# Transformer decoder layer: causal self-attention, memory attention and an MLP

A Trainium2 kernel in raw Bass, and a series of changes to it. Each change is traced through the code, then its result is given.

`schedule` turns cost figures into one list, `plan`, and the tensor, vector, scalar, GpSimd and sync streams each walk it and pick out their own stages. Scores, projections and MLP products rotate through the free PSUM banks, where `open_slot` makes the tensor engine wait until the earlier tile has been emptied. Attention outputs collect in `heads`, apart from the free banks, until the scalar engine drains them to `headsT`, and `norm` transposes them with the identity columns in `used_rows`. Before the plan, six small products (`folded`) build combined weights in banks 0 to 5, and the `fold_out` copies take them to SBUF. All ordering between engines is by explicit semaphores; in the plan their wait values are mostly counted from stage numbers.

## The kernel

This version passes the check below. Parts that the changes do not touch are left out, as marked.

~~~python
import concourse.bass as bass
from concourse import mybir
from contextlib import ExitStack
F32 = mybir.dt.float32
F32R = mybir.dt.float32r
BF16 = mybir.dt.bfloat16
ALU = mybir.AluOpType
ACT = mybir.ActivationFunctionType
AX = mybir.AxisListType
B, T, C = 4, 256, 128
MEM = 512
NH, HS = 16, 8
KVL = QL = 64
NG, HG = 4, 4
P = 128
QT = T // P
KT2 = (MEM + T) // P
PARTS = 3
SLOTS = 6
STRIP = 32
PAIRS = NH // 2
HALF = P // 2
DATA = SLOTS * HS
ROWS = DATA + PARTS
ONES = 1.0019378662109375
SCALE = float(HS) ** -0.5
EPS = 1e-5
NEG = -3.0e38
BANK = 512
FM, FH = 64, 16
FG = FM * FH // P
FS = FM // HG
UNITS = 2 * B
UNIT_ORDER = (0, 1, 2, 3, 4, 5, 6, 7)
ORDER = [(u, g) for u in UNIT_ORDER for g in range(NG)]
STEPS = len(ORDER)
FREE_BANKS = 7
HEADS_BANK = 7
PRING = 8
SPL = 3
ROWBUFS = 4
BLANK_AFTER = (2, 4, 6)
W64 = {"dq": 0, "uqT": 128, "dkv": 256}
W64_COLS = 384
WA = {"uk": 0, "uv": 64, "oT": 128, "ident": 256}
WA_COLS = 384
WB = {"q": 0, "k": 128, "v": 256, "out": 384, "win": 512, "fout": 640, "w1": 768, "w2": 1024, "bin": 1280, "b2": 1281}
WB_COLS = 1284
EITHER = ("v1", "vm", "v2", "x1T", "yT", "x2T", "s", "hid", "g")
SPLIT = ("qk", "m")
MISC = ("shift", "norm", "wo", "mo") + EITHER + SPLIT
MLP = ("x2T", "s", "hid", "g", "mo")
LATE = [(("qk", 0), 0), (("qk", 1), 0), (("v1", 0), 0), (("qk", 2), 0), (("v1", 1), 0),
        (("m", 0), 2), (("vm", 0), 4), (("qk", 3), 6), (("m", 1), 8), (("vm", 1), 10), (("m", 2), 16), (("vm", 2), 17),
        (("m", 3), 20), (("vm", 3), 21)]
LATE_STEP = dict(LATE)
COST = {"start": 9000, "s_ahead": 3000, "t_ahead": 1300, "slack": 60, "lat": 200, "switch": 110, "load": 90,
        "window": 0, "borrow": 400, "gap": 350, "fill": 115, "filled": 0.6, "pv_soon": 300, "pv_few": 1, "pv_left": 3, "pv_hold": 400,
        "p_misc": 0.0, "p_late": 1.0, "p_mlp": 4.0, "p_behind": 0.5, "p_pv": 2.5, "p_pv_on": 1.0, "p_row": 0.5, "p_switch": 0.3}
PE_COST = {"pv": 430, "pv_half": 225, "shift": 120, "norm": 1050, "x1T": 220, "yT": 220, "x2T": 220, "qk": 880,
           "m": 880, "v1": 900, "vm": 900, "v2": 450, "wo": 450, "s": 430, "hid": 440, "g": 900, "mo": 450}
ACT_COST = {"T512": 525, "T256": 290, "shift": 370, "drain": 390, "x1T": 330, "yT": 330, "x2T": 330, "qk": 530, "m": 530,
            "v1": 540, "vm": 540, "v2": 340, "s": 400, "g": 400, "hid": 530, "rows": 900}
DVE_COST = {"S512": 610, "S384": 480, "comb": 200, "norm": 700, "x1T": 400, "yT": 400, "x2T": 400, "qk": 660, "m": 660,
            "v1": 650, "vm": 650, "v2": 410, "s": 420, "g": 420, "hid": 610, "ln1": 1300, "wo": 1300, "mo": 1300, "apply": 700,
            "low": 900}
POOL_COST = {"hilo": 1100, "causal": 680, "rstd": 1250, "after": 950, "low": 1700}
SP_COST = {"put_qk": 1800, "put_m": 1400, "take_qk": 900, "take_m": 900, "put_lands": 2300, "take_lands": 2300, "rows": 900,
           "rows_land": 2200}
def unit(t):
    return ORDER[t][0]
def group(t):
    return ORDER[t][1]
def kind(t):
    return 1 if unit(t) < B else 2
def s_units(t):
    own = [("own", j, 0) for j in range(HG)]
    return own if kind(t) == 1 else [("mem", 2 * a + r, qt) for a in range(2) for qt in range(QT) for r in range(2)] + own
def key_tiles(t):
    return (0, 1) if kind(t) == 1 else (0, 1, 4, 5, 2, 3)
def own_tile(t, k):
    kt = key_tiles(t)[k] - (0 if kind(t) == 1 else MEM // P)
    return kt if kt >= 0 else None
def masked_before(s):
    return s_units(s[1])[s[2]][0] == "own" if s[0] == "S" else kind(s[1]) == 1
def masked_after(t, k):
    return kind(t) == 2 and own_tile(t, k) is not None
def rows_on_act(t):
    return kind(t) == 1
def low_on_dve(s):
    return s == ("qk", 0)
def mode_of(s):
    return {"S": "tiles", "T": "tiles", "pv": "columns", "shift": "columns", "hid": "strips", "g": "columns"}.get(s[0], "whole")
def half_of(s):
    return s_units(s[1])[s[2]][1] % 2 if s[0] == "S" else s[3]
def score_cols(s):
    if s[0] == "S":
        return (P + T + T, 3) if masked_before(s) else (MEM, 1)
    cols = 2 * (T if own_tile(s[1], s[2]) != 1 else P)
    return (cols + T, 3) if masked_before(s) else (cols, 2)
def schedule():
    plan, done, on_act = [], {}, set()
    free = {"pe": COST["start"], "act": COST["start"] - 500, "dve": COST["start"] - 200, "pool": COST["start"], "sp": 0}
    free_at = [0] * FREE_BANKS
    holder = [None] * FREE_BANKS
    half_free = [0, 0]
    slot_of, before = {}, {}
    NEVER = float("inf")
    chain = []
    pv_order, t_order, spl_order = [], [], []
    mode = ["whole"]
    def run(engine, ready, cost):
        free[engine] = max(free[engine], ready) + cost
        return free[engine]
    def when(*stages):
        return max((done.get(s, NEVER) for s in stages), default=0)
    def pe_start(s, r):
        if mode_of(s) != mode[0]:
            return max(max(half_free) + COST["switch"], free["pe"] + COST["switch"], r)
        return max(half_free[half_of(s)] if s[0] in ("S", "T") else max(half_free), free["pe"], r)
    def run_pe(s, r, cost):
        now = pe_start(s, r)
        if mode_of(s) != mode[0]:
            now += COST["load"]
            mode[0] = mode_of(s)
        half_free[:] = [now + cost] * 2
        free["pe"] = now + (cost if mode[0] != "tiles" else 30)
        return now + cost
# ... lines 129 to 159 left out
    def slot_for(s, start):
        k = min(range(FREE_BANKS), key=lambda k: (max(free_at[k], start), free_at[k]))
        return k, max(start, free_at[k])
    def start_of(s, r=None):
        r = ready(s) if r is None else r
        if r == NEVER:
            return r
        start = pe_start(s, r)
        return start if s[0] == "pv" else slot_for(s, start)[1]
    def take_slot(s, start):
        k, start = slot_for(s, start)
        slot_of[s], before[s] = k, holder[k]
        holder[k] = s
        free_at[k] = NEVER
        return start
# ... lines 175 to 191 left out
    def emit(s):
# ... lines 193 to 257 left out
        elif what == "apply":
            done[s] = run("dve", r, DVE_COST["apply"]) + 60
            if s[1] != "mo":
                run("pool", done[s], POOL_COST["after"])
                chain.append(("x1T" if s[1] == "ln1" else "x2T", s[2]))
    def fill(gap):
        k = min(range(FREE_BANKS), key=lambda k: (free_at[k], -k))
        n = int(min(gap, 4000) * COST["filled"] // COST["fill"])
        if free_at[k] <= free["pe"] and n:
            plan.append(("warm", n, k, holder[k]))
            mode[0] = "whole"
            free["pe"] += n * COST["fill"] + COST["switch"]
    def spl_free():
        n = len(spl_order) - SPL
        return [("put",) + spl_order[n]] if n >= 0 else []
    def y_free(u):
        at = UNIT_ORDER.index(u) - 2
        return [("yT", UNIT_ORDER[at] - B)] if at >= 0 and UNIT_ORDER[at] >= B else []
# ... lines 276 to 292 left out
    while maxima or exps or pvs or chain:
# ... lines 294 to 306 left out
        if pvs:
            waiting_tiles = len(t_order) - len(pv_order)
            ready_tiles = sum(1 for s in pvs[:PRING] if done.get(("probs",) + s[1:], NEVER) <= now + COST["pv_soon"])
            rank = COST["p_behind" if waiting_tiles >= PRING - COST["pv_left"] else "p_pv_on" if mode[0] == "columns" else "p_pv"]
            start = start_of(pvs[0])
            if mode[0] != "columns" and ready_tiles < COST["pv_few"] and pvs[COST["pv_few"]:] and start < NEVER:
# ... lines 313 to 338 left out
def decoder_layer(nc, x_rows, xT, ctxT, w64, wa, wb, biases, out):
    ctx = ExitStack()
    with ctx:
        def sb(name, shape, dt=F32):
            return ctx.enter_context(nc.sbuf_tensor(name, shape, dt))
        def sem(name):
            return ctx.enter_context(nc.semaphore(name))
# ... lines 346 to 354 left out
        neg = sb("neg", [P, HG, 2, P], BF16)
        negT = sb("negT", [P, HG, 2, P], BF16)
        minus_half = sb("minus_half", [P, QT])
        bias_sb = sb("bias_sb", [P, 2 * C])
        x_sb = sb("x_sb", [P, B * QT, C])
        xT_sb = sb("xT_sb", [P, B * T])
        ctxT_sb = sb("ctxT_sb", [P, B * MEM])
        qk = sb("qk", [P, B, PAIRS, 2, T], BF16)
        km = sb("km", [P, B, PAIRS, MEM], BF16)
        v1 = sb("v1", [P, B * QT, NH, HS + 1])
        v2 = sb("v2", [P, B, KT2, NH, HS + 1])
        spl = sb("spl", [P, SPL, 2 * PARTS, T], BF16)
        left = sb("left", [P, SPL, BANK])
        probs = sb("probs", [P, PRING, 2, BANK])
        pm1 = sb("pm1", [P, 2, HG, 6])
        pm2 = sb("pm2", [P, 2, HG, 6])
        maxima = sb("maxima", [P, ROWBUFS, QT, HG])
        max_left = sb("max_left", [P, ROWBUFS, QT, HG])
        max_s = sb("max_s", [P, ROWBUFS, QT, 2, PARTS, 2], BF16)
        shift_rows = sb("shift_rows", [PARTS * HG, ROWBUFS, T], BF16)
        headsT = sb("headsT", [P, 2 * NG, T])
        rsum = sb("rsum", [P, 2, QT, NH])
        y = sb("y", [P, 2, QT, C])
        res = sb("res", [P, QT, C])
        stats = sb("stats", [P, QT, 6])
        moments = sb("moments", [P, QT, 2])
        vpe = sb("vpe", [P, QT])
        rstd = sb("rstd", [P, QT])
        x1b = sb("x1b", [P, B, QT, C])
        x1T = sb("x1T", [P, 2, T])
        x1 = x_sb.rearrange("p (b q) c -> p b q c", b=B)
        yT, x2T, s_sb, g_sb = (xT_sb[:, n * T:(n + 1) * T] for n in range(4))
        hid = ctxT_sb.rearrange("p (f t) -> p f t", f=FG)
        scr_qk = nc.dram_tensor("scr_qk", [UNITS, P, SLOTS, 2, T], BF16, kind="Internal").ap()
        scr_m = nc.dram_tensor("scr_m", [B, P, SLOTS, MEM], BF16, kind="Internal").ap()
        psum = ctx.enter_context(nc.psum_tensor("psum", [P, 8 * BANK], F32))
        def bank(n, banks=1):
            return psum[:, n * BANK:(n + banks) * BANK]
        heads = bank(HEADS_BANK)
        w64_in, wa_in, wb_in, bias_in = (sem(n) for n in ("w64_in", "wa_in", "wb_in", "bias_in"))
        x_in, xT_in, xT_rest_in, ctxT_in = sem("x_in"), sem("xT_in"), sem("xT_rest_in"), sem("ctxT_in")
        warm_ready, const_v, neg_zero, neg_ready, ident_ready, unit_ready, pm_ready, heads_zero = (
            sem(n) for n in ("warm_ready", "const_v", "neg_zero", "neg_ready", "ident_ready", "unit_ready", "pm_ready", "heads_zero"))
        qk_ones, km_ones = [sem(f"qk_ones{u}") for u in range(B)], sem("km_ones")
        fold_ready, fold_act, fold_dve = sem("fold_ready"), sem("fold_act"), sem("fold_dve")
        s_ready, t_ready, act_misc_ready, dve_misc_ready = (
            sem(n) for n in ("s_ready", "t_ready", "act_misc_ready", "dve_misc_ready"))
        reduced, exp_done, act_misc_done, dve_misc_done = (
            sem(n) for n in ("reduced", "exp_done", "act_misc_done", "dve_misc_done"))
        combined, max_step, max_split = sem("combined"), sem("max_step"), sem("max_split")
        rows_in = [sem(f"rows_in{g}") for g in range(NG)]
        causal_done, pv_done, drained = sem("causal_done"), sem("pv_done"), sem("drained")
        split_ready, split_high, split_left = sem("split_ready"), sem("split_high"), sem("split_left")
        split_mid = [sem(f"split_mid{n}") for n in range(UNITS + B)]
# ... lines 409 to 417 left out
        def numbered(stages):
            return {s: n for n, s in enumerate(stages)}
# ... lines 420 to 437 left out
        def misc_ready(s):
            if s in split_no:
                return split_ready, split_no[s] + 1
            return (act_misc_ready, act_no[s] + 1) if s in act_no else (dve_misc_ready, dve_no[s] + 1)
        def emptied(s):
            if s[0] == "S":
                return reduced, s_no[s] + 1
            if s[0] == "T":
                return exp_done, t_no[s] + 1
            if s in split_no:
                return split_left, split_no[s] + 1
            return (act_misc_done, act_no[s] + 1) if s in act_no else (dve_misc_done, dve_no[s] + 1)
        def rows_landed(t):
            return 32 * sum(1 for x in range(t + 1) if group(x) == group(t))
        def put_size(i):
            return 16 * (4 if splits[i][0] == "qk" else 3)
        def bank_of(s):
            return bank(bank_of_stage[s])
        def parts_of(s):
            tile = spl[:, split_no[s] % SPL, :, :]
            if s[0] == "m":
                third = tile.rearrange("p (n k) t -> p n (k t)", n=PARTS)
                return third[:, 2, :], third[:, 1, :], third[:, 0, :]
            return tile[:, 0::5, :], tile[:, 2:4, :], (tile[:, 4, :], tile[:, 1, :])
        def own_blocks(m):
            return m[:, 0:3 * P].rearrange("p (n c) -> p n c", n=3)
        def copy_out(s, m):
            what, n = s[0], s[1]
            if what == "x1T":
                return x1T[:, n % 2, :], m[:, 0:T]
            if what in ("yT", "x2T"):
                return {"yT": yT, "x2T": x2T}[what], m[:, 0:T]
            dst = {"v1": v1[:, 4 * n:4 * n + 4] if n < 2 else None, "vm": v2[:, n, 0:4], "v2": v2[:, n, 4:6]}[what]
            cols = dst.shape[1] * P
            return dst.rearrange("p n h d -> p (n h) d")[:, :, 0:HS], m[:, 0:cols].rearrange("p (n d) -> p n d", d=HS)
        def strip(tile, j, rows):
            return tile[STRIP * j:STRIP * j + rows]
        def half(tile, r, rows):
            return tile[HALF * r:HALF * r + rows]
        def wb1(name):
            return wb_sb[:, WB[name]:WB[name] + 1]
        block = ctx.enter_context(nc.Block())
        def ones_under(engine, keys):
            return engine.memset(keys.bitcast(F32), ONES)
        def send_rows(engine, t):
            g = group(t)
            for r in range(2):
                rows = PARTS * 2
                dst = qk[HALF * r + DATA:HALF * r + ROWS, unit(t) % B, 2 * g:2 * g + 2, 0, :]
                engine.dma_start(dst, shift_rows[rows * r:rows * (r + 1), t % ROWBUFS, :]).then_inc(rows_in[g], 16)
        def low_parts(engine, s):
            i = split_no[s]
            rest = left[:, i % SPL, :]
            _, mid, low = parts_of(s)
            if s[0] == "m":
                engine.tensor_copy(mid, rest).then_inc(split_mid[i], 1)
            else:
                engine.tensor_copy(mid, rest.rearrange("p (n t) -> p n t", n=2)).then_inc(split_mid[i], 1)
            return rest, mid, low
        @block.sync
        def _(sp):
            sp.dma_start(w64_sb[:, :], w64).then_inc(w64_in, 16)
            sp.dma_start(wa_sb[:, :], wa).then_inc(wa_in, 16)
            sp.wait_ge(wa_in, 16)
            sp.dma_start(xT_sb[:, T:], xT[:, T:]).then_inc(xT_rest_in, 16)
            sp.dma_start(wb_sb[:, :], wb).then_inc(wb_in, 16)
            for s in plan:
                if s[0] == "rows" and not rows_on_act(s[1]):
                    sem_, value = emptied(("shift", s[1]))
                    sp.wait_ge(sem_, value)
                    send_rows(sp, s[1])
                elif s[0] == "put":
                    what, n = s[1], s[2]
                    i = split_no[(what, n)]
                    sp.wait_ge(split_done[i], 1)
                    parts = spl[:, i % SPL, :, :]
                    if what == "qk":
                        scr = scr_qk[n]
                        sp.dma_start(scr[:, 0:3, :, :], parts).then_inc(put_done[i], 16)
                        sp.dma_start(scr[:, 3:5, 0, :], parts[:, 0:4:2, :]).then_inc(put_done[i], 16)
                        sp.dma_start(scr[:, 3:5, 1, :], parts[:, 3:6:2, :]).then_inc(put_done[i], 16)
                        sp.dma_start(scr[:, 5, :, :], parts[:, 0::5, :]).then_inc(put_done[i], 16)
                    else:
                        scr, third = scr_m[n], parts.rearrange("p (n k) t -> p n (k t)", n=PARTS)
                        sp.dma_start(scr[:, 0:3, :], third).then_inc(put_done[i], 16)
                        sp.dma_start(scr[:, 3:5, :], third[:, 1:3, :]).then_inc(put_done[i], 16)
                        sp.dma_start(scr[:, 5, :], third[:, 2, :]).then_inc(put_done[i], 16)
                    if i == 0:
                        sp.dma_start(ctxT_sb[:, :], ctxT).then_inc(ctxT_in, 16)
                        sp.dma_start(x_sb[:, :, :], x_rows.rearrange("(n p) c -> p n c", p=P)).then_inc(x_in, 16)
                        sp.dma_start(bias_sb[:, :], biases.to_broadcast([P, 2 * C])).then_inc(bias_in, 16)
                elif s[0] == "take":
                    what, n = s[1], s[2]
                    i = split_no[(what, n)]
                    sp.wait_ge(put_done[i], put_size(i))
                    if what == "qk":
                        sp.wait_ge(qk_ones[n % B], 1)
                        src = scr_qk[n].rearrange("(p r d) s a t -> r (d s) p (a t)", p=PAIRS, r=2)
                        for r in range(2):
                            dst = half(qk[:, n % B], r, DATA).rearrange("k p a t -> k p (a t)")
                            sp.dma_start(dst, src[r]).then_inc(qk_in[n], 16)
                    else:
                        sp.wait_ge(km_ones, n + 1)
                        src = scr_m[n].rearrange("(p r d) s t -> r (d s) p t", p=PAIRS, r=2)
                        for r in range(2):
                            sp.dma_start(half(km[:, n], r, DATA), src[r]).then_inc(m_in[n], 16)
                elif s[0] == "apply" and s[1] == "mo":
                    b = s[2]
                    sp.wait_ge(x3_ready, order_of["mo"][("mo", b)] + 1)
                    sp.dma_start(out[b].rearrange("(n p) c -> p n c", p=P), x1[:, b, :, :]).then_inc(stored[b], 16)
            for b in range(B):
                sp.wait_ge(stored[b], 16)
        @block.gpsimd
        def _(pool):
            def ones_under_memory(b):
                ones_under(nc.gpsimd, km[:, b]).then_inc(km_ones, 1)
            nc.gpsimd.memset(neg[:, :, :, :], 0.0).then_inc(neg_zero, 1)
            nc.gpsimd.memset(negT[:, :, :, :], 0.0).then_inc(neg_zero, 1)
            pool.wait_ge(neg_zero, 2)
            for r in range(2):
                rows = half(neg, r, STRIP)
                nc.gpsimd.affine_select(out=rows, in_=rows, compare_op=ALU.is_ge, fill=NEG, base=0,
                                        pattern=[[STRIP, HG], [0, 2], [-1, P]], channel_multiplier=1).then_inc(neg_ready, 1)
                pool.wait_ge(neg_ready, r + 1)
            for r in range(2):
                rows = half(negT, r, STRIP)
                nc.gpsimd.affine_select(out=rows, in_=rows, compare_op=ALU.is_ge, fill=NEG, base=0,
                                        pattern=[[-STRIP, HG], [0, 2], [1, P]], channel_multiplier=-1).then_inc(neg_ready, 1)
                pool.wait_ge(neg_ready, r + 3)
            nc.gpsimd.memset(pm1[:, :, :, :], NEG).then_inc(pm_ready, 1)
            nc.gpsimd.memset(pm2[:, :, :, :], NEG).then_inc(pm_ready, 1)
            ones_under(nc.gpsimd, qk[:, 2, :, 1, :]).then_inc(qk_ones[2], 1)
            nc.gpsimd.memset(v1[:, :, :, HS], 1.0).then_inc(const_v, 1)
            nc.gpsimd.memset(v2[:, :, :, :, HS], 1.0).then_inc(const_v, 1)
            nc.gpsimd.memset(minus_half[:, :], -0.5).then_inc(const_v, 1)
            ones_under_memory(0)
            ones_under(nc.gpsimd, qk[:, 3, :, 1, :]).then_inc(qk_ones[3], 1)
            steps = 0
            for s in plan:
                if s[0] == "S" and s == last_of_step[s[1]]:
                    t = s[1]
                    n = step_no[t]
                    pool.wait_ge(combined, n + 1)
                    if n >= ROWBUFS:
                        x = [x for x in step_no if step_no[x] == n - ROWBUFS][0]
                        sem_, value = misc_ready(("shift", x))
                        pool.wait_ge(sem_, value)
                    full = maxima[:, t % ROWBUFS].rearrange("p q (r a) -> p q r a", r=2)
                    rest = max_left[:, t % ROWBUFS].rearrange("p q (r a) -> p q r a", r=2)
                    high, mid, low = (max_s[:, t % ROWBUFS, :, :, k, :] for k in range(PARTS))
                    nc.gpsimd.tensor_copy(high, full).then_inc(max_step, 1)
                    pool.wait_ge(max_step, 3 * n + 1)
                    nc.gpsimd.tensor_sub(rest, full, high).then_inc(max_step, 1)
                    pool.wait_ge(max_step, 3 * n + 2)
                    nc.gpsimd.tensor_copy(mid, rest).then_inc(max_step, 1)
                    pool.wait_ge(max_step, 3 * n + 3)
                    nc.gpsimd.tensor_sub(low, rest, mid).then_inc(max_split, 1)
                    if n in BLANK_AFTER:
                        ones_under_memory(1 + BLANK_AFTER.index(n))
                elif s in causal_no:
                    t, k = s[1], s[2]
                    tile = probs[:, tile_no[(t, k)] % PRING]
                    pool.wait_ge(exp_done, t_no[s] + 1)
                    cols = P if own_tile(t, k) else T
                    tile = tile[:, :, 0:2 * cols].rearrange("p r (a q) -> p r a q", a=2)[:, :, :, 0:P]
                    nc.gpsimd.affine_select(out=tile, in_=tile, compare_op=ALU.is_ge, fill=0.0, base=0,
                                            pattern=[[0, 2], [0, 2], [1, P]], channel_multiplier=-1).then_inc(causal_done, 1)
                elif s in split_no and not low_on_dve(s):
                    i = split_no[s]
                    pool.wait_ge(split_left, i + 1)
                    rest, mid, low = low_parts(nc.gpsimd, s)
                    pool.wait_ge(split_mid[i], 1)
                    if s[0] == "m":
                        nc.gpsimd.tensor_sub(low, rest, mid).then_inc(split_done[i], 1)
                    else:
                        nc.gpsimd.tensor_sub(low[0], rest[:, 0:T], mid[:, 0, :])
                        nc.gpsimd.tensor_sub(low[1], rest[:, T:], mid[:, 1, :]).then_inc(split_done[i], 1)
                elif s in ln_no:
                    n = ln_no[s]
                    pool.wait_ge(var_ready, n + 1)
                    nc.gpsimd.tensor_scalar_add(vpe[:, :], moments[:, :, 1], EPS).then_inc(pool_step, 1)
                    steps += 1
                    pool.wait_ge(pool_step, steps)
                    nc.gpsimd.tensor_tensor(rstd[:, :], vpe[:, :], minus_half[:, :], ALU.pow).then_inc(rstd_ready, 1)
                elif s[0] == "apply" and s[1] != "mo":
                    kind_, b = s[1], s[2]
                    pool.wait_ge(bias_in, 16)
                    pool.wait_ge(x1_ready if kind_ == "ln1" else x2_ready, order_of[kind_][(kind_, b)] + 1)
                    bias = bias_sb[:, 0:C] if kind_ == "ln1" else bias_sb[:, C:2 * C]
                    for i in range(QT):
                        last = nc.gpsimd.tensor_add(x1b[:, b, i, :], x1[:, b, i, :], bias)
                    last.then_inc(x1b_ready if kind_ == "ln1" else x2b_ready, 1)
        @block.scalar
        def _(act):
            act.dma_start(xT_sb[:, 0:T], xT[:, 0:T]).then_inc(xT_in, 16)
            def fold_out(n, dst):
                act.wait_ge(fold_ready, n + 1)
                nc.scalar.activation(dst, bank(n)[:, 0:P], ACT.Copy).then_inc(fold_act, 1)
            fold_out(1, w1[:, 0, :])
            fold_out(4, w1[:, 1, :])
            fold_out(5, w1[:, 2, :])
            for s in plan:
                what = s[0]
                if what == "T":
                    t, k, r = s[1:]
                    ring = tile_no[(t, k)]
                    act.wait_ge(t_ready, t_no[s] + 1)
                    if ring >= PRING:
                        act.wait_ge(pv_done, ring - PRING + 1)
                    cols = T if own_tile(t, k) == 1 else BANK
                    nc.scalar.activation(probs[:, ring % PRING, r, 0:cols], bank_of(s)[:, 0:cols], ACT.Exp,
                                         scale=SCALE).then_inc(exp_done, 1)
                elif what == "drain":
                    t = s[1]
                    act.wait_ge(pv_done, pv_no[("pv", t, len(key_tiles(t)) - 1)] + 1)
                    if t >= 2 * NG:
                        sem_, value = misc_ready(("norm", unit(t - 2 * NG)))
                        act.wait_ge(sem_, value)
                    nc.scalar.activation(headsT[:, t % (2 * NG), :], heads[:, 0:T], ACT.Copy).then_inc(drained, 1)
                elif s in split_no:
                    i = split_no[s]
                    act.wait_ge(split_ready, i + 1)
                    if i >= SPL:
                        act.wait_ge(put_done[i - SPL], put_size(i - SPL))
                    m = bank_of(s) if what == "m" else bank_of(s).rearrange("p (n t) -> p n t", n=2)
                    nc.scalar.activation(parts_of(s)[0], m, ACT.Copy).then_inc(split_high, 1)
                elif what == "rows" and rows_on_act(s[1]):
                    sem_, value = emptied(("shift", s[1]))
                    act.wait_ge(sem_, value)
                    send_rows(act, s[1])
                elif s in act_no:
                    act.wait_ge(act_misc_ready, act_no[s] + 1)
                    m = bank_of(s)
                    if what == "shift":
                        t = s[1]
                        if t >= ROWBUFS:
                            act.wait_ge(rows_in[group(t - ROWBUFS)], rows_landed(t - ROWBUFS))
                        last = nc.scalar.activation(shift_rows[:, t % ROWBUFS, :], m[0:PARTS * HG, 0:T], ACT.Copy, scale=-1.0)
                    elif what == "hid":
                        last = nc.scalar.activation(hid[:, 2 * s[2]:2 * s[2] + 2, :].rearrange("p f t -> p (f t)"), m, ACT.Relu)
                    elif what in ("s", "g"):
                        last = nc.scalar.activation(s_sb if what == "s" else g_sb, m[:, 0:T], ACT.Identity,
                                                    bias=wb1("bin" if what == "s" else "b2"))
                    else:
                        dst, src = copy_out(s, m)
                        last = nc.scalar.activation(dst, src, ACT.Copy)
                    last.then_inc(act_misc_done, 1)
        @block.vector
        def _(dve):
            steps = [0]
            def link(ins):
                steps[0] += 1
                ins.then_inc(vec_step, 1)
                dve.wait_ge(vec_step, steps[0])
            def fold_out(n, dst):
                dve.wait_ge(fold_ready, n + 1)
                nc.vector.tensor_copy(dst, bank(n)[0:dst.shape[0], 0:P]).then_inc(fold_dve, 1)
            nc.vector.memset(warm[:, :], 0.0).then_inc(warm_ready, 1)
            nc.vector.memset(heads[:, 0:T], 0.0).then_inc(heads_zero, 1)
            nc.vector.memset(unit_b[:, :], 0.0).then_inc(unit_ready, 1)
            fold_out(0, fold[:, 0, :])
            fold_out(2, fold[0:KVL, 1, :])
            fold_out(3, fold[0:KVL, 2, :])
            ones_under(nc.vector, qk[:, 0, :, 1, :]).then_inc(qk_ones[0], 1)
            dve.wait_ge(wa_in, 16)
            dve.wait_ge(unit_ready, 1)
            ident = wa_sb[:, WA["ident"]:WA["ident"] + P]
            nc.vector.tensor_copy(ident_b[:, :], ident).then_inc(ident_ready, 1)
            for r in range(2):
                nc.vector.tensor_copy(half(unit_b, r, STRIP), half(ident, r, STRIP)[:, HALF * r:HALF * r + STRIP]).then_inc(ident_ready, 1)
            ones_under(nc.vector, qk[:, 1, :, 1, :]).then_inc(qk_ones[1], 1)
            def res_free(s):
                if ln_no[s]:
                    last = norms[ln_no[s] - 1]
                    dve.wait_ge({"ln1": x1_ready, "wo": x2_ready, "mo": x3_ready}[last[0]], order_of[last[0]][last] + 1)
            def row_moments():
                for i in range(QT):
                    last = nc.vector.bn_stats(stats[:, i, :], res[:, i, :])
                link(last)
                for i in range(QT):
                    last = nc.vector.bn_aggr(moments[:, i, :], stats[:, i, :])
                last.then_inc(var_ready, 1)
            for s in plan:
                what = s[0]
                if what == "S":
# ... lines 723 to 731 left out
                    if src == "mem":
                        nc.vector.tensor_reduce(pm[:, place, 1 + 4 * qt:2 + 4 * qt], m, axis=AX.X, op=ALU.max).then_inc(reduced, 1)
                    else:
                        nc.vector.tensor_reduce(pm[:, place, 2:5], own_blocks(m), axis=AX.X, op=ALU.max).then_inc(reduced, 1)
                    if s == last_of_step[t]:
                        if step_no[t] >= ROWBUFS:
# ... lines 738 to 742 left out
                elif s in split_no:
# ... lines 744 to 747 left out
                    if what == "qk":
                        rest, m = (x.rearrange("p (n t) -> p n t", n=2) for x in (rest, m))
                    nc.vector.tensor_sub(rest, m, high).then_inc(split_left, 1)
                    if low_on_dve(s):
                        dve.wait_ge(split_left, i + 1)
                        rest, mid, low = low_parts(nc.vector, s)
                        dve.wait_ge(split_mid[i], 1)
                        nc.vector.tensor_sub(low[0], rest[:, 0:T], mid[:, 0, :])
                        nc.vector.tensor_sub(low[1], rest[:, T:], mid[:, 1, :]).then_inc(split_done[i], 1)
                elif what == "ln1":
                    b = s[1]
# ... lines 759 to 771 left out
                elif s in dve_no:
                    dve.wait_ge(dve_misc_ready, dve_no[s] + 1)
                    m = bank_of(s)
                    if what == "norm":
# ... lines 776 to 779 left out
                        dst = y[:, u % 2, :, :].rearrange("p i (h d) -> p i h d", h=NH)
                        nc.vector.tensor_tensor(dst, o[:, :, :, 0:HS], sums, ALU.mult).then_inc(dve_misc_done, 1)
                    elif what in ("wo", "mo"):
                        b, n = s[1], ln_no[s]
# ... lines 784 to 798 left out
                    else:
                        dst, src = copy_out(s, m)
                        nc.vector.tensor_copy(dst, src).then_inc(dve_misc_done, 1)
        @block.tensor
        def _(pe):
            ident = wa_sb[:, WA["ident"]:WA["ident"] + P]
            def w64c(name, cols=P):
                return w64_sb[:, W64[name]:W64[name] + cols]
            def wbc(name):
                return wb_sb[:, WB[name]:WB[name] + P]
            used_rows = ident.rearrange("p (j r) -> p j r", j=HG)[:, :, 0:HS + 1]
            def folded(n, lhs, rhs, rows=P):
                nc.tensor.matmul(bank(n)[0:rows, 0:P], lhs, rhs, start=True, stop=True).then_inc(fold_ready, 1)
            def keep_warm(n, m):
                for _ in range(n):
                    nc.tensor.matmul(m[:, 0:T], warm[:, 0:P], warm[:, 0:T], start=True, stop=True)
            uk, uv, oT = wa_sb[:, 0:KVL], wa_sb[:, KVL:2 * KVL], wa_sb[:, WA["oT"]:WA["oT"] + P]
            pe.wait_ge(warm_ready, 1)
            for n in range(FREE_BANKS):
                for half_bank in range(2):
                    keep_warm(2, bank(n)[:, half_bank * T:(half_bank + 1) * T])
            pe.wait_ge(w64_in, 16)
            folded(0, w64c("uqT"), w64c("dq"))
            folded(1, w64c("dq"), w64c("uqT"))
            keep_warm(2, bank(5))
            pe.wait_ge(wa_in, 16)
            pe.wait_ge(fold_dve, 1)
            folded(2, uk, fold[:, 0, :], KVL)
            folded(3, uv, oT, KVL)
            keep_warm(2, bank(5))
            pe.wait_ge(fold_dve, 2)
            folded(4, w64c("dkv"), fold[0:KVL, 1, :])
            pe.wait_ge(fold_dve, 3)
            folded(5, w64c("dkv"), fold[0:KVL, 2, :])
            pe.wait_ge(fold_act, 3)
            pe.wait_ge(heads_zero, 1)
            def open_slot(s):
                before = before_in_bank[s]
                if before is not None:
                    sem_, value = emptied(before)
                    pe.wait_ge(sem_, value)
            def wait_misc(s):
                sem_, value = emptied(s)
                pe.wait_ge(sem_, value)
            def open_scores(s):
                t = s[1]
                u = unit(t)
                if first_of_step[s[:2]] == s:
                    if s[0] == "T":
                        pe.wait_ge(rows_in[group(t)], rows_landed(t))
                    elif group(t) == 0:
# ... lines 850 to 852 left out
                        if u == 0:
                            pe.wait_ge(neg_ready, 4)
                            pe.wait_ge(ident_ready, 3)
                open_slot(s)
            def in_tiles(o, lhs, rhs, start, stop):
                for c in range(HG):
                    last = nc.tensor.matmul(o[STRIP * c:STRIP * (c + 1)], lhs[:, STRIP * c:STRIP * (c + 1)], rhs, start=start,
                                            stop=stop, skip_group_check=True)
                return last
            def mask(o, r, rows):
                for c in range(HG):
                    last = nc.tensor.matmul(o[STRIP * c:STRIP * (c + 1)], half(unit_b, r, HALF), half(rows, r, HALF)[:, c, :, :],
                                            start=False, stop=True, skip_group_check=True)
                return last
# ... lines 867 to 896 left out
            for s in plan:
# ... lines 898 to 907 left out
                elif what == "pv":
                    t, k = s[1], s[2]
                    g, u = group(t), unit(t)
                    b, kt = u % B, key_tiles(t)[k]
                    last_stage = ("T", t, k, 1)
                    if masked_after(t, k):
                        pe.wait_ge(causal_done, causal_no[last_stage] + 1)
                    pe.wait_ge(exp_done, max(t_no[("T", t, k, r)] for r in range(2)) + 1)
                    if k == 0 and t:
                        pe.wait_ge(drained, t)
                    if k == 0 and g == 0:
                        pe.wait_ge(const_v, 3)
                        for x in ([("v1", u // 2)] if u < B else [("vm", b), ("v2", b)]):
                            wait_misc(x)
                    q0 = P if own_tile(t, k) == 1 else 0
                    for j in range(HG):
                        v = v1[:, b * QT + kt, g * HG + j, :] if u < B else v2[:, b, kt, g * HG + j, :]
                        a, r = j // 2, j % 2
                        weights = probs[:, tile_no[(t, k)] % PRING, r, a * (T - q0):(a + 1) * (T - q0)]
                        last = nc.tensor.matmul(heads[STRIP * j:STRIP * j + HS + 1, q0:T], v, weights, start=(k == 0),
                                                stop=(k == len(key_tiles(t)) - 1))
                    last.then_inc(pv_done, 1)
                elif what in MISC:
                    open_slot(s)
                    m = bank_of(s)
                    if what == "shift":
                        t = s[1]
                        pe.wait_ge(max_split, step_no[t] + 1)
                        for qt in range(QT):
                            parts = max_s[:, t % ROWBUFS, qt].rearrange("p r k a -> p (r k a)")
                            last = nc.tensor.matmul(m[0:PARTS * HG, qt * P:(qt + 1) * P], parts, ident_b[:, :], start=True,
                                                    stop=True)
                    elif what == "norm":
                        u = s[1]
                        pe.wait_ge(drained, ORDER.index((u, NG - 1)) + 1)
                        for qt in range(QT):
                            for g in range(NG):
                                at, cols = ORDER.index((u, g)) % (2 * NG), HG * (HS + 1)
                                n = qt * NG + g
                                last = nc.tensor.matmul(m[:, n * cols:(n + 1) * cols], headsT[:, at, qt * P:(qt + 1) * P],
                                                        used_rows, start=True, stop=True)
                    elif what in ("x1T", "yT", "x2T"):
                        b = s[1]
                        if what == "x1T":
                            pe.wait_ge(x1_ready, order_of["ln1"][("ln1", b)] + 1)
                            src = x1[:, b]
                        elif what == "yT":
                            wait_misc(("norm", B + b))
                            src = y[:, b % 2]
                        else:
                            pe.wait_ge(x2_ready, order_of["wo"][("wo", b)] + 1)
                            src = x1[:, b]
                        for i in range(QT):
                            last = nc.tensor.transpose(m[:, i * P:(i + 1) * P], src[:, i, :], ident)
                    elif what == "qk":
                        u = s[1]
                        if u < B:
                            pe.wait_ge(xT_in if u == 0 else xT_rest_in, 16)
                            src, wq, wk = xT_sb[:, u * T:(u + 1) * T], w1[:, 0, :], w1[:, 1, :]
                        else:
                            wait_misc(("x1T", u - B))
                            src, wq, wk = x1T[:, u % 2, :], wbc("q"), wbc("k")
                        nc.tensor.matmul(m[:, 0:T], wq, src, start=True, stop=True)
# ... lines 971 to 987 left out
                    elif what == "v2":
                        wait_misc(("x1T", s[1]))
                        for i in range(QT):
                            last = nc.tensor.matmul(m[:, i * P:(i + 1) * P], x1T[:, s[1] % 2, i * P:(i + 1) * P], wbc("v"),
                                                    start=True, stop=True)
                    elif what == "wo":
                        wait_misc(("yT", s[1]))
                        for i in range(QT):
                            last = nc.tensor.matmul(m[:, i * P:(i + 1) * P], yT[:, i * P:(i + 1) * P], wbc("out"), start=True,
                                                    stop=True)
                    elif what == "s":
                        wait_misc(("x2T", s[1]))
                        last = nc.tensor.matmul(m[:, 0:T], wbc("win"), x2T, start=True, stop=True)
                    elif what == "hid":
# ... lines 1002 to 1006 left out
                    elif what == "g":
                        for j in range(HG):
                            wait_misc(("hid", s[1], j))
                        for k in range(2):
                            for c in range(HG):
# ... lines 1012 to 1022 left out
def kernel(**inputs):
# ... lines 1024 to 1028 left out
    def in_strips(w):
        o = np.zeros((HG, STRIP) + w.shape[1:], f32)
        o[:, 0:FS] = w.reshape((HG, FS) + w.shape[1:])
        return o.reshape((P,) + w.shape[1:])
# ... lines 1033 to 1057 left out
    args = [nc.dram_tensor(k, v.shape, F32, kind="ExternalInput").ap() for k, v in arrays.items()]
    out = nc.dram_tensor("out", (B, T, C), F32, kind="ExternalOutput").ap()
# ... lines 1060 to 1063 left out
~~~

## The check

Each version is built for the chip and then run in the instruction-level simulator with its race detector on. The run must end, and the outputs must be finite and agree with the reference within bounds. A version can fail by a data race (a PSUM bank conflict among them), a semaphore race, a deadlock, NaN or inf, wrong values, a read of memory that it has not written, or a refusal by the build. The simulator fills memory that was never written with NaN and refuses most reads of bytes that still belong to an earlier tile.

## Change 1, to the kernel above

~~~diff
--- before.py
+++ after.py
@@ -34,8 +34,8 @@
 UNIT_ORDER = (0, 1, 2, 3, 4, 5, 6, 7)
 ORDER = [(u, g) for u in UNIT_ORDER for g in range(NG)]
 STEPS = len(ORDER)
-FREE_BANKS = 7
-HEADS_BANK = 7
+FREE_BANKS = 6
+HEADS_BANK = 6
 PRING = 8
 SPL = 3
 ROWBUFS = 4
@@ -54,12 +54,12 @@
         (("m", 0), 2), (("vm", 0), 4), (("qk", 3), 6), (("m", 1), 8), (("vm", 1), 10), (("m", 2), 16), (("vm", 2), 17),
         (("m", 3), 20), (("vm", 3), 21)]
 LATE_STEP = dict(LATE)
-COST = {"start": 9000, "s_ahead": 3000, "t_ahead": 1300, "slack": 60, "lat": 200, "switch": 110, "load": 90,
-        "window": 0, "borrow": 400, "gap": 350, "fill": 115, "filled": 0.6, "pv_soon": 300, "pv_few": 1, "pv_left": 3, "pv_hold": 400,
-        "p_misc": 0.0, "p_late": 1.0, "p_mlp": 4.0, "p_behind": 0.5, "p_pv": 2.5, "p_pv_on": 1.0, "p_row": 0.5, "p_switch": 0.3}
-PE_COST = {"pv": 430, "pv_half": 225, "shift": 120, "norm": 1050, "x1T": 220, "yT": 220, "x2T": 220, "qk": 880,
+COST = {"start": 9000, "s_ahead": 1500, "t_ahead": 1300, "slack": 60, "lat": 200, "switch": 110, "load": 90,
+        "window": 150, "borrow": 400, "gap": 350, "fill": 115, "filled": 0.6, "pv_soon": 300, "pv_few": 1, "pv_left": 2, "pv_hold": 0,
+        "p_misc": 0.0, "p_late": 1.0, "p_mlp": 4.0, "p_behind": 1.0, "p_pv": 3.0, "p_pv_on": 2.2, "p_row": 2.0, "p_switch": 0.7}
+PE_COST = {"pv": 430, "pv_half": 225, "shift": 120, "norm": 2000, "x1T": 220, "yT": 220, "x2T": 220, "qk": 880,
            "m": 880, "v1": 900, "vm": 900, "v2": 450, "wo": 450, "s": 430, "hid": 440, "g": 900, "mo": 450}
-ACT_COST = {"T512": 525, "T256": 290, "shift": 370, "drain": 390, "x1T": 330, "yT": 330, "x2T": 330, "qk": 530, "m": 530,
+ACT_COST = {"T512": 525, "T256": 290, "shift": 370, "drain": 600, "x1T": 330, "yT": 330, "x2T": 330, "qk": 530, "m": 530,
             "v1": 540, "vm": 540, "v2": 340, "s": 400, "g": 400, "hid": 530, "rows": 900}
 DVE_COST = {"S512": 610, "S384": 480, "comb": 200, "norm": 700, "x1T": 400, "yT": 400, "x2T": 400, "qk": 660, "m": 660,
             "v1": 650, "vm": 650, "v2": 410, "s": 420, "g": 420, "hid": 610, "ln1": 1300, "wo": 1300, "mo": 1300, "apply": 700,
@@ -90,7 +90,7 @@
 def low_on_dve(s):
     return s == ("qk", 0)
 def mode_of(s):
-    return {"S": "tiles", "T": "tiles", "pv": "columns", "shift": "columns", "hid": "strips", "g": "columns"}.get(s[0], "whole")
+    return {"S": "tiles", "T": "tiles", "pv": "tiles", "shift": "tiles", "hid": "strips", "g": "columns"}.get(s[0], "whole")
 def half_of(s):
     return s_units(s[1])[s[2]][1] % 2 if s[0] == "S" else s[3]
 def score_cols(s):
@@ -372,7 +372,7 @@
         max_left = sb("max_left", [P, ROWBUFS, QT, HG])
         max_s = sb("max_s", [P, ROWBUFS, QT, 2, PARTS, 2], BF16)
         shift_rows = sb("shift_rows", [PARTS * HG, ROWBUFS, T], BF16)
-        headsT = sb("headsT", [P, 2 * NG, T])
+        headsT = sb("headsT", [P, 2 * NG, 2, T])
         rsum = sb("rsum", [P, 2, QT, NH])
         y = sb("y", [P, 2, QT, C])
         res = sb("res", [P, QT, C])
@@ -390,7 +390,7 @@
         psum = ctx.enter_context(nc.psum_tensor("psum", [P, 8 * BANK], F32))
         def bank(n, banks=1):
             return psum[:, n * BANK:(n + banks) * BANK]
-        heads = bank(HEADS_BANK)
+        heads = bank(HEADS_BANK, 2).rearrange("p (h t) -> p h t", h=2)
         w64_in, wa_in, wb_in, bias_in = (sem(n) for n in ("w64_in", "wa_in", "wb_in", "bias_in"))
         x_in, xT_in, xT_rest_in, ctxT_in = sem("x_in"), sem("xT_in"), sem("xT_rest_in"), sem("ctxT_in")
         warm_ready, const_v, neg_zero, neg_ready, ident_ready, unit_ready, pm_ready, heads_zero = (
@@ -634,7 +634,7 @@
                 act.wait_ge(fold_ready, n + 1)
                 nc.scalar.activation(dst, bank(n)[:, 0:P], ACT.Copy).then_inc(fold_act, 1)
             fold_out(1, w1[:, 0, :])
-            fold_out(4, w1[:, 1, :])
+            fold_out(3, w1[:, 1, :])
             fold_out(5, w1[:, 2, :])
             for s in plan:
                 what = s[0]
@@ -653,7 +653,7 @@
                     if t >= 2 * NG:
                         sem_, value = misc_ready(("norm", unit(t - 2 * NG)))
                         act.wait_ge(sem_, value)
-                    nc.scalar.activation(headsT[:, t % (2 * NG), :], heads[:, 0:T], ACT.Copy).then_inc(drained, 1)
+                    nc.scalar.activation(headsT[:, t % (2 * NG), :, :], heads[:, :, 0:T], ACT.Copy).then_inc(drained, 1)
                 elif s in split_no:
                     i = split_no[s]
                     act.wait_ge(split_ready, i + 1)
@@ -693,7 +693,7 @@
                 dve.wait_ge(fold_ready, n + 1)
                 nc.vector.tensor_copy(dst, bank(n)[0:dst.shape[0], 0:P]).then_inc(fold_dve, 1)
             nc.vector.memset(warm[:, :], 0.0).then_inc(warm_ready, 1)
-            nc.vector.memset(heads[:, 0:T], 0.0).then_inc(heads_zero, 1)
+            nc.vector.memset(heads[:, :, 0:T], 0.0).then_inc(heads_zero, 1)
             nc.vector.memset(unit_b[:, :], 0.0).then_inc(unit_ready, 1)
             fold_out(0, fold[:, 0, :])
             fold_out(2, fold[0:KVL, 1, :])
@@ -924,8 +924,9 @@
                         v = v1[:, b * QT + kt, g * HG + j, :] if u < B else v2[:, b, kt, g * HG + j, :]
                         a, r = j // 2, j % 2
                         weights = probs[:, tile_no[(t, k)] % PRING, r, a * (T - q0):(a + 1) * (T - q0)]
-                        last = nc.tensor.matmul(heads[STRIP * j:STRIP * j + HS + 1, q0:T], v, weights, start=(k == 0),
-                                                stop=(k == len(key_tiles(t)) - 1))
+                        for h in range(2):
+                            last = nc.tensor.matmul(heads[STRIP * j:STRIP * j + HS + 1, h, q0:T], half(v, h, HALF),
+                                                    half(weights, h, HALF), start=(k == 0), stop=(k == len(key_tiles(t)) - 1))
                     last.then_inc(pv_done, 1)
                 elif what in MISC:
                     open_slot(s)
@@ -944,8 +945,9 @@
                             for g in range(NG):
                                 at, cols = ORDER.index((u, g)) % (2 * NG), HG * (HS + 1)
                                 n = qt * NG + g
-                                last = nc.tensor.matmul(m[:, n * cols:(n + 1) * cols], headsT[:, at, qt * P:(qt + 1) * P],
-                                                        used_rows, start=True, stop=True)
+                                for h in range(2):
+                                    last = nc.tensor.matmul(m[:, n * cols:(n + 1) * cols], headsT[:, at, h, qt * P:(qt + 1) * P],
+                                                            used_rows, start=(h == 0), stop=(h == 1))
                     elif what in ("x1T", "yT", "x2T"):
                         b = s[1]
                         if what == "x1T":
~~~

The change splits each `pv` product into two row halves in two `heads` banks, sums them in `norm`, retunes the scheduler, and makes the scalar engine's second fold copy read bank 3. Two things are to be checked: whether both halves of `headsT` accumulate into one sum in `norm`, and whether bank 3 holds the product meant for `w1[:, 1, :]` when `fold_out(3, w1[:, 1, :])` reads it.

In `norm`, each of eight groups writes its own 36 columns, `m[:, n * cols:(n + 1) * cols]`, with `h` 0 under `start=True` and then `h` 1 under `start=False`. The two are adjacent in the stream and matmuls complete in program order, so the second adds to the first. A later group's `start` clears written-bits, not data. The first place holds.

`folded` raises `fold_ready` once per product, so `folded(3, uv, oT, KVL)` brings it to 4. The vector stream's `fold_out(3, fold[0:KVL, 2, :])` waits for 4 and reads partitions 0-63 of bank 3. The scalar stream's `fold_out(3, w1[:, 1, :])` also waits for 4 and reads partitions 0-127. It has no wait on `fold_dve`, so one increment frees both reads and nothing orders them. The Trainium skill's page on PSUM says two engines on one bank and quadrant collide, reads included.

Bank 3 also holds the wrong product: the one for `w1[:, 1, :]` goes to bank 4. That second fault shows only in later values; the reads race first.

Verdict: it fails with a data race.

Result: the version failed with a data race.

~~~text
PsumBankConflict: PSUM bank conflict (core 0): Activation READ(psum) and the earlier DVE READ(psum) both use PSUM bank 3, partitions 0-31, and nothing orders them: the earlier instruction is DVE instruction #6 and engine Activation is only synchronized with DVE instructions through #4. Two engines may not access one 2048-byte PSUM bank within the same 32-partition quadrant at the same time, reads included and whether or not their bytes overlap (here partitions 0-63 on DVE and 0-127 on Activation): the bank is one single-ported RAM per partition and the hardware does not arbitrate. On trn2 the NEFF runs to completion and NRT reports TRAINIUM_NC_ERROR_TYPE_PSUM_COLLISION (NRT_EXEC_COMPLETED_WITH_ERR, code 1004), a colliding read can return corrupted data and a colliding Activation or DVE write is mostly dropped; measured for every pairing of a PE write, an Activation read or write and a DVE read or write in one block, clean across quadrants and across banks. Order the two with a semaphore wait, or put them on different banks. (neuron-cc's scheduler fences such pairs, in a pass concourse does not run; Tile serializes the accesses to each PSUM bank.)
[cut]
~~~

## Change 2, to the kernel above

~~~diff
--- before.py
+++ after.py
@@ -34,8 +34,8 @@
 UNIT_ORDER = (0, 1, 2, 3, 4, 5, 6, 7)
 ORDER = [(u, g) for u in UNIT_ORDER for g in range(NG)]
 STEPS = len(ORDER)
-FREE_BANKS = 7
-HEADS_BANK = 7
+FREE_BANKS = 6
+HEADS_BANK = 6
 PRING = 8
 SPL = 3
 ROWBUFS = 4
@@ -54,12 +54,12 @@
         (("m", 0), 2), (("vm", 0), 4), (("qk", 3), 6), (("m", 1), 8), (("vm", 1), 10), (("m", 2), 16), (("vm", 2), 17),
         (("m", 3), 20), (("vm", 3), 21)]
 LATE_STEP = dict(LATE)
-COST = {"start": 9000, "s_ahead": 3000, "t_ahead": 1300, "slack": 60, "lat": 200, "switch": 110, "load": 90,
-        "window": 0, "borrow": 400, "gap": 350, "fill": 115, "filled": 0.6, "pv_soon": 300, "pv_few": 1, "pv_left": 3, "pv_hold": 400,
-        "p_misc": 0.0, "p_late": 1.0, "p_mlp": 4.0, "p_behind": 0.5, "p_pv": 2.5, "p_pv_on": 1.0, "p_row": 0.5, "p_switch": 0.3}
-PE_COST = {"pv": 430, "pv_half": 225, "shift": 120, "norm": 1050, "x1T": 220, "yT": 220, "x2T": 220, "qk": 880,
+COST = {"start": 9000, "s_ahead": 2200, "t_ahead": 1300, "slack": 60, "lat": 200, "switch": 110, "load": 90,
+        "window": 0, "borrow": 400, "gap": 500, "fill": 115, "filled": 0.6, "pv_soon": 300, "pv_few": 1, "pv_left": 1, "pv_hold": 0,
+        "p_misc": 0.0, "p_late": 4.0, "p_mlp": 2.2, "p_behind": 2.0, "p_pv": 2.2, "p_pv_on": 2.2, "p_row": 2.0, "p_switch": 0}
+PE_COST = {"pv": 430, "pv_half": 225, "shift": 120, "norm": 2000, "x1T": 220, "yT": 220, "x2T": 220, "qk": 880,
            "m": 880, "v1": 900, "vm": 900, "v2": 450, "wo": 450, "s": 430, "hid": 440, "g": 900, "mo": 450}
-ACT_COST = {"T512": 525, "T256": 290, "shift": 370, "drain": 390, "x1T": 330, "yT": 330, "x2T": 330, "qk": 530, "m": 530,
+ACT_COST = {"T512": 525, "T256": 290, "shift": 370, "drain": 600, "x1T": 330, "yT": 330, "x2T": 330, "qk": 530, "m": 530,
             "v1": 540, "vm": 540, "v2": 340, "s": 400, "g": 400, "hid": 530, "rows": 900}
 DVE_COST = {"S512": 610, "S384": 480, "comb": 200, "norm": 700, "x1T": 400, "yT": 400, "x2T": 400, "qk": 660, "m": 660,
             "v1": 650, "vm": 650, "v2": 410, "s": 420, "g": 420, "hid": 610, "ln1": 1300, "wo": 1300, "mo": 1300, "apply": 700,
@@ -90,7 +90,7 @@
 def low_on_dve(s):
     return s == ("qk", 0)
 def mode_of(s):
-    return {"S": "tiles", "T": "tiles", "pv": "columns", "shift": "columns", "hid": "strips", "g": "columns"}.get(s[0], "whole")
+    return {"S": "tiles", "T": "tiles", "pv": "tiles", "shift": "columns", "hid": "strips", "g": "columns"}.get(s[0], "whole")
 def half_of(s):
     return s_units(s[1])[s[2]][1] % 2 if s[0] == "S" else s[3]
 def score_cols(s):
@@ -372,7 +372,7 @@
         max_left = sb("max_left", [P, ROWBUFS, QT, HG])
         max_s = sb("max_s", [P, ROWBUFS, QT, 2, PARTS, 2], BF16)
         shift_rows = sb("shift_rows", [PARTS * HG, ROWBUFS, T], BF16)
-        headsT = sb("headsT", [P, 2 * NG, T])
+        headsT = sb("headsT", [P, 2 * NG, 2, T])
         rsum = sb("rsum", [P, 2, QT, NH])
         y = sb("y", [P, 2, QT, C])
         res = sb("res", [P, QT, C])
@@ -390,7 +390,7 @@
         psum = ctx.enter_context(nc.psum_tensor("psum", [P, 8 * BANK], F32))
         def bank(n, banks=1):
             return psum[:, n * BANK:(n + banks) * BANK]
-        heads = bank(HEADS_BANK)
+        heads = bank(HEADS_BANK, 2).rearrange("p (h t) -> p h t", h=2)
         w64_in, wa_in, wb_in, bias_in = (sem(n) for n in ("w64_in", "wa_in", "wb_in", "bias_in"))
         x_in, xT_in, xT_rest_in, ctxT_in = sem("x_in"), sem("xT_in"), sem("xT_rest_in"), sem("ctxT_in")
         warm_ready, const_v, neg_zero, neg_ready, ident_ready, unit_ready, pm_ready, heads_zero = (
@@ -653,7 +653,7 @@
                     if t >= 2 * NG:
                         sem_, value = misc_ready(("norm", unit(t - 2 * NG)))
                         act.wait_ge(sem_, value)
-                    nc.scalar.activation(headsT[:, t % (2 * NG), :], heads[:, 0:T], ACT.Copy).then_inc(drained, 1)
+                    nc.scalar.activation(headsT[:, t % (2 * NG), :, :], heads[:, :, 0:T], ACT.Copy).then_inc(drained, 1)
                 elif s in split_no:
                     i = split_no[s]
                     act.wait_ge(split_ready, i + 1)
@@ -693,7 +693,7 @@
                 dve.wait_ge(fold_ready, n + 1)
                 nc.vector.tensor_copy(dst, bank(n)[0:dst.shape[0], 0:P]).then_inc(fold_dve, 1)
             nc.vector.memset(warm[:, :], 0.0).then_inc(warm_ready, 1)
-            nc.vector.memset(heads[:, 0:T], 0.0).then_inc(heads_zero, 1)
+            nc.vector.memset(heads[:, :, 0:T], 0.0).then_inc(heads_zero, 1)
             nc.vector.memset(unit_b[:, :], 0.0).then_inc(unit_ready, 1)
             fold_out(0, fold[:, 0, :])
             fold_out(2, fold[0:KVL, 1, :])
@@ -924,8 +924,9 @@
                         v = v1[:, b * QT + kt, g * HG + j, :] if u < B else v2[:, b, kt, g * HG + j, :]
                         a, r = j // 2, j % 2
                         weights = probs[:, tile_no[(t, k)] % PRING, r, a * (T - q0):(a + 1) * (T - q0)]
-                        last = nc.tensor.matmul(heads[STRIP * j:STRIP * j + HS + 1, q0:T], v, weights, start=(k == 0),
-                                                stop=(k == len(key_tiles(t)) - 1))
+                        for h in range(2):
+                            last = nc.tensor.matmul(heads[STRIP * j:STRIP * j + HS + 1, h, q0:T], half(v, h, HALF),
+                                                    half(weights, h, HALF), start=(k == 0), stop=(k == len(key_tiles(t)) - 1))
                     last.then_inc(pv_done, 1)
                 elif what in MISC:
                     open_slot(s)
@@ -944,8 +945,9 @@
                             for g in range(NG):
                                 at, cols = ORDER.index((u, g)) % (2 * NG), HG * (HS + 1)
                                 n = qt * NG + g
-                                last = nc.tensor.matmul(m[:, n * cols:(n + 1) * cols], headsT[:, at, qt * P:(qt + 1) * P],
-                                                        used_rows, start=True, stop=True)
+                                for h in range(2):
+                                    last = nc.tensor.matmul(m[:, n * cols:(n + 1) * cols], headsT[:, at, h, qt * P:(qt + 1) * P],
+                                                            used_rows, start=(h == 0), stop=(h == 1))
                     elif what in ("x1T", "yT", "x2T"):
                         b = s[1]
                         if what == "x1T":
~~~

The change splits each `pv` product into two row halves kept in two `heads` banks, leaves six free banks, sums the halves in `norm`, and retunes the scheduler. Two things are to be checked: whether every element of both `heads` banks that the drain copies to `headsT` has been written, and whether the `start` and `stop` flags in `norm` add both halves without disturbing neighbouring sums in the bank.

`heads` is now banks 6 and 7. The vector engine zeroes `heads[:, :, 0:T]`, 128 partitions by two by 256 columns, and the tensor stream passes `pe.wait_ge(heads_zero, 1)` before the plan. `pv` then writes nine rows per strip in both banks, each strip and half in its own quadrant and bank, so no `start` clears another sum's bits, and the drain copies exactly the zeroed range after the step's last `pv`. `slot_for` and the warm-up loop use `range(FREE_BANKS)`, banks 0 to 5, so no other stage touches 6 or 7. Every drained element is written.

`norm` forms eight sums of 36 columns, 288 of the bank's 512. For each, `h` 0 has `start=True` and `h` 1 follows at once without it. The Trainium skill's page on PSUM says the starting flag clears written-bits over the bank, not data, and that matmuls complete in order. So `h` 1 finds its bits set and adds, while finished sums keep their data.

The new costs reorder the one `plan` that all streams walk; `open_slot` still waits for `emptied(before)`, and `pv` at `k == 0` for `drained`.

Verdict: it passes the check.

Result: the version passed the check.

## Change 3, on top of change 2

~~~diff
--- before.py
+++ after.py
@@ -40,6 +40,7 @@
 SPL = 3
 ROWBUFS = 4
 BLANK_AFTER = (2, 4, 6)
+WARM = 9
 W64 = {"dq": 0, "uqT": 128, "dkv": 256}
 W64_COLS = 384
 WA = {"uk": 0, "uv": 64, "oT": 128, "ident": 256}
@@ -54,9 +55,9 @@
         (("m", 0), 2), (("vm", 0), 4), (("qk", 3), 6), (("m", 1), 8), (("vm", 1), 10), (("m", 2), 16), (("vm", 2), 17),
         (("m", 3), 20), (("vm", 3), 21)]
 LATE_STEP = dict(LATE)
-COST = {"start": 9000, "s_ahead": 2200, "t_ahead": 1300, "slack": 60, "lat": 200, "switch": 110, "load": 90,
-        "window": 0, "borrow": 400, "gap": 500, "fill": 115, "filled": 0.6, "pv_soon": 300, "pv_few": 1, "pv_left": 1, "pv_hold": 0,
-        "p_misc": 0.0, "p_late": 4.0, "p_mlp": 2.2, "p_behind": 2.0, "p_pv": 2.2, "p_pv_on": 2.2, "p_row": 2.0, "p_switch": 0}
+COST = {"start": 9000, "s_ahead": 1500, "t_ahead": 1300, "slack": 60, "lat": 200, "switch": 110, "load": 90,
+        "window": 150, "borrow": 400, "gap": 350, "fill": 115, "filled": 0.6, "pv_soon": 300, "pv_few": 1, "pv_left": 2, "pv_hold": 0,
+        "p_misc": 0.0, "p_late": 1.0, "p_mlp": 4.0, "p_behind": 1.0, "p_pv": 3.0, "p_pv_on": 2.2, "p_row": 2.0, "p_switch": 0.7}
 PE_COST = {"pv": 430, "pv_half": 225, "shift": 120, "norm": 2000, "x1T": 220, "yT": 220, "x2T": 220, "qk": 880,
            "m": 880, "v1": 900, "vm": 900, "v2": 450, "wo": 450, "s": 430, "hid": 440, "g": 900, "mo": 450}
 ACT_COST = {"T512": 525, "T256": 290, "shift": 370, "drain": 600, "x1T": 330, "yT": 330, "x2T": 330, "qk": 530, "m": 530,
@@ -90,7 +91,7 @@
 def low_on_dve(s):
     return s == ("qk", 0)
 def mode_of(s):
-    return {"S": "tiles", "T": "tiles", "pv": "tiles", "shift": "columns", "hid": "strips", "g": "columns"}.get(s[0], "whole")
+    return {"S": "tiles", "T": "tiles", "pv": "tiles", "shift": "tiles", "hid": "strips", "g": "columns"}.get(s[0], "whole")
 def half_of(s):
     return s_units(s[1])[s[2]][1] % 2 if s[0] == "S" else s[3]
 def score_cols(s):
@@ -634,7 +635,7 @@
                 act.wait_ge(fold_ready, n + 1)
                 nc.scalar.activation(dst, bank(n)[:, 0:P], ACT.Copy).then_inc(fold_act, 1)
             fold_out(1, w1[:, 0, :])
-            fold_out(4, w1[:, 1, :])
+            fold_out(3, w1[:, 1, :])
             fold_out(5, w1[:, 2, :])
             for s in plan:
                 what = s[0]
@@ -697,7 +698,7 @@
             nc.vector.memset(unit_b[:, :], 0.0).then_inc(unit_ready, 1)
             fold_out(0, fold[:, 0, :])
             fold_out(2, fold[0:KVL, 1, :])
-            fold_out(3, fold[0:KVL, 2, :])
+            fold_out(4, fold[0:KVL, 2, :])
             ones_under(nc.vector, qk[:, 0, :, 1, :]).then_inc(qk_ones[0], 1)
             dve.wait_ge(wa_in, 16)
             dve.wait_ge(unit_ready, 1)
@@ -814,9 +815,7 @@
                     nc.tensor.matmul(m[:, 0:T], warm[:, 0:P], warm[:, 0:T], start=True, stop=True)
             uk, uv, oT = wa_sb[:, 0:KVL], wa_sb[:, KVL:2 * KVL], wa_sb[:, WA["oT"]:WA["oT"] + P]
             pe.wait_ge(warm_ready, 1)
-            for n in range(FREE_BANKS):
-                for half_bank in range(2):
-                    keep_warm(2, bank(n)[:, half_bank * T:(half_bank + 1) * T])
+            keep_warm(2 * WARM, bank(5))
             pe.wait_ge(w64_in, 16)
             folded(0, w64c("uqT"), w64c("dq"))
             folded(1, w64c("dq"), w64c("uqT"))
@@ -824,10 +823,10 @@
             pe.wait_ge(wa_in, 16)
             pe.wait_ge(fold_dve, 1)
             folded(2, uk, fold[:, 0, :], KVL)
-            folded(3, uv, oT, KVL)
+            folded(4, uv, oT, KVL)
             keep_warm(2, bank(5))
             pe.wait_ge(fold_dve, 2)
-            folded(4, w64c("dkv"), fold[0:KVL, 1, :])
+            folded(3, w64c("dkv"), fold[0:KVL, 1, :])
             pe.wait_ge(fold_dve, 3)
             folded(5, w64c("dkv"), fold[0:KVL, 2, :])
             pe.wait_ge(fold_act, 3)
~~~

The change limits the opening warm-up to `bank(5)`, exchanges banks 3 and 4 between two fold products, and retunes the scheduler. Two things are to be checked: whether each `fold_out` wait on `fold_ready` implies that the product in its bank is finished, and whether every later read of the banks no longer warmed covers only elements that a stage has written.

`fold_ready` rises in issue order: banks 0, 1 and 2 bring it to 3, `folded(4, uv, oT, KVL)` to 4, and `folded(3, w64c("dkv"), fold[0:KVL, 1, :])` to 5. `fold_out(n, ...)` waits for n + 1. The vector stream's `fold_out(4, fold[0:KVL, 2, :])` waits for 5, after its product. The scalar stream's `fold_out(3, w1[:, 1, :])` waits for 4, which says that the first four products, up to bank 4's, are finished. At that count the tensor stream still has `keep_warm(2, bank(5))` and `pe.wait_ge(fold_dve, 2)` ahead of the product for bank 3, so the copy is released one product early.

In the version it starts from, the opening loop wrote zeros over both halves of banks 0 to 5. Now `keep_warm(2 * WARM, bank(5))` writes only 256 columns of bank 5, and bank 3 has no writer before its fold. The scalar engine therefore reads 128 by 128 elements of bank 3 that nothing has written.

The unordered write of bank 3 by the tensor engine is a second fault. The read is met first because it is released earlier.

Verdict: it reads memory that it has not written, or goes out of bounds.

Result: the version read memory that it had not written, or went out of bounds.

~~~text
RuntimeError: Attempt to read data for psum tensor psum (id: 1) accessed memory that's uninitialized
~~~

## Change 4, on top of change 2

~~~diff
--- before.py
+++ after.py
@@ -40,6 +40,7 @@
 SPL = 3
 ROWBUFS = 4
 BLANK_AFTER = (2, 4, 6)
+WARM = 9
 W64 = {"dq": 0, "uqT": 128, "dkv": 256}
 W64_COLS = 384
 WA = {"uk": 0, "uv": 64, "oT": 128, "ident": 256}
@@ -54,9 +55,9 @@
         (("m", 0), 2), (("vm", 0), 4), (("qk", 3), 6), (("m", 1), 8), (("vm", 1), 10), (("m", 2), 16), (("vm", 2), 17),
         (("m", 3), 20), (("vm", 3), 21)]
 LATE_STEP = dict(LATE)
-COST = {"start": 9000, "s_ahead": 2200, "t_ahead": 1300, "slack": 60, "lat": 200, "switch": 110, "load": 90,
-        "window": 0, "borrow": 400, "gap": 500, "fill": 115, "filled": 0.6, "pv_soon": 300, "pv_few": 1, "pv_left": 1, "pv_hold": 0,
-        "p_misc": 0.0, "p_late": 4.0, "p_mlp": 2.2, "p_behind": 2.0, "p_pv": 2.2, "p_pv_on": 2.2, "p_row": 2.0, "p_switch": 0}
+COST = {"start": 9000, "s_ahead": 1500, "t_ahead": 1300, "slack": 60, "lat": 200, "switch": 110, "load": 90,
+        "window": 150, "borrow": 400, "gap": 350, "fill": 115, "filled": 0.6, "pv_soon": 300, "pv_few": 1, "pv_left": 2, "pv_hold": 0,
+        "p_misc": 0.0, "p_late": 1.0, "p_mlp": 4.0, "p_behind": 1.0, "p_pv": 3.0, "p_pv_on": 2.2, "p_row": 2.0, "p_switch": 0.7}
 PE_COST = {"pv": 430, "pv_half": 225, "shift": 120, "norm": 2000, "x1T": 220, "yT": 220, "x2T": 220, "qk": 880,
            "m": 880, "v1": 900, "vm": 900, "v2": 450, "wo": 450, "s": 430, "hid": 440, "g": 900, "mo": 450}
 ACT_COST = {"T512": 525, "T256": 290, "shift": 370, "drain": 600, "x1T": 330, "yT": 330, "x2T": 330, "qk": 530, "m": 530,
@@ -90,7 +91,7 @@
 def low_on_dve(s):
     return s == ("qk", 0)
 def mode_of(s):
-    return {"S": "tiles", "T": "tiles", "pv": "tiles", "shift": "columns", "hid": "strips", "g": "columns"}.get(s[0], "whole")
+    return {"S": "tiles", "T": "tiles", "pv": "tiles", "shift": "tiles", "hid": "strips", "g": "columns"}.get(s[0], "whole")
 def half_of(s):
     return s_units(s[1])[s[2]][1] % 2 if s[0] == "S" else s[3]
 def score_cols(s):
@@ -558,7 +559,6 @@
                 rows = half(neg, r, STRIP)
                 nc.gpsimd.affine_select(out=rows, in_=rows, compare_op=ALU.is_ge, fill=NEG, base=0,
                                         pattern=[[STRIP, HG], [0, 2], [-1, P]], channel_multiplier=1).then_inc(neg_ready, 1)
-                pool.wait_ge(neg_ready, r + 1)
             for r in range(2):
                 rows = half(negT, r, STRIP)
                 nc.gpsimd.affine_select(out=rows, in_=rows, compare_op=ALU.is_ge, fill=NEG, base=0,
@@ -697,7 +697,7 @@
             nc.vector.memset(unit_b[:, :], 0.0).then_inc(unit_ready, 1)
             fold_out(0, fold[:, 0, :])
             fold_out(2, fold[0:KVL, 1, :])
-            fold_out(3, fold[0:KVL, 2, :])
+            fold_out(4, fold[0:KVL, 2, :])
             ones_under(nc.vector, qk[:, 0, :, 1, :]).then_inc(qk_ones[0], 1)
             dve.wait_ge(wa_in, 16)
             dve.wait_ge(unit_ready, 1)
@@ -814,20 +814,18 @@
                     nc.tensor.matmul(m[:, 0:T], warm[:, 0:P], warm[:, 0:T], start=True, stop=True)
             uk, uv, oT = wa_sb[:, 0:KVL], wa_sb[:, KVL:2 * KVL], wa_sb[:, WA["oT"]:WA["oT"] + P]
             pe.wait_ge(warm_ready, 1)
-            for n in range(FREE_BANKS):
-                for half_bank in range(2):
-                    keep_warm(2, bank(n)[:, half_bank * T:(half_bank + 1) * T])
+            keep_warm(2 * WARM, bank(6))
             pe.wait_ge(w64_in, 16)
             folded(0, w64c("uqT"), w64c("dq"))
             folded(1, w64c("dq"), w64c("uqT"))
-            keep_warm(2, bank(5))
+            keep_warm(2, bank(6))
             pe.wait_ge(wa_in, 16)
             pe.wait_ge(fold_dve, 1)
             folded(2, uk, fold[:, 0, :], KVL)
-            folded(3, uv, oT, KVL)
-            keep_warm(2, bank(5))
+            folded(4, uv, oT, KVL)
+            keep_warm(2, bank(6))
             pe.wait_ge(fold_dve, 2)
-            folded(4, w64c("dkv"), fold[0:KVL, 1, :])
+            folded(3, w64c("dkv"), fold[0:KVL, 1, :])
             pe.wait_ge(fold_dve, 3)
             folded(5, w64c("dkv"), fold[0:KVL, 2, :])
             pe.wait_ge(fold_act, 3)
~~~

The change moves the warm-up matmuls to `bank(6)`, exchanges two fold products' banks in the tensor and vector streams, drops a `neg_ready` wait, and retunes the scheduler. Two things are to be checked: whether the warm-up writes to `bank(6)` are ordered against the memset of `heads`, and whether `fold_out(4, w1[:, 1, :])` reads the product meant for `w1[:, 1, :]`.

The vector stream first issues the memset of `warm`, which raises `warm_ready`, and next `nc.vector.memset(heads[:, :, 0:T], 0.0)`, which covers banks 6 and 7 and raises `heads_zero`. The tensor stream waits for `warm_ready` at 1 and then starts `keep_warm(2 * WARM, bank(6))`, 18 matmuls over 128 partitions and 256 columns of bank 6. Its `pe.wait_ge(heads_zero, 1)` stands only after the last fold. Nothing orders the first warm-up write against the memset. Both write zeros, but by the Trainium skill's page on PSUM, writes of two engines to one bank and quadrant collide whatever their bytes.

The fold banks hold a second fault. `folded(4, uv, oT, KVL)` fills 64 partitions of bank 4, and both `fold_out(4, fold[0:KVL, 2, :])` and `fold_out(4, w1[:, 1, :])` read that bank at count 5, while the product for `w1[:, 1, :]` lies in bank 3 unread. Those reads need five products, so the warm-up is met first.

The dropped `neg_ready` wait is harmless: the two selects touch partitions 0-31 and 64-95.

Verdict: it fails with a data race.

Result: the version failed with a data race.

~~~text
PsumBankConflict: PSUM bank conflict (core 0): PE WRITE(psum) and the earlier DVE WRITE(psum) both use PSUM bank 6, partitions 0-31, and nothing orders them: the earlier instruction is DVE instruction #2 and engine PE is only synchronized with DVE instructions through #1. Two engines may not access one 2048-byte PSUM bank within the same 32-partition quadrant at the same time, reads included and whether or not their bytes overlap (here partitions 0-127 on DVE and 0-127 on PE): the bank is one single-ported RAM per partition and the hardware does not arbitrate. On trn2 the NEFF runs to completion and NRT reports TRAINIUM_NC_ERROR_TYPE_PSUM_COLLISION (NRT_EXEC_COMPLETED_WITH_ERR, code 1004), a colliding read can return corrupted data and a colliding Activation or DVE write is mostly dropped; measured for every pairing of a PE write, an Activation read or write and a DVE read or write in one block, clean across quadrants and across banks. Order the two with a semaphore wait, or put them on different banks. (neuron-cc's scheduler fences such pairs, in a pass concourse does not run; Tile serializes the accesses to each PSUM bank.)
[cut]
~~~
